# A change to a kernel

A Trainium2 kernel in raw Bass. Each change is traced through the code before it is run; then its result is given, and at the end why.

## The inputs

From the reference program:

~~~python
kernel_name = 'mk_gnn_preln_d4_gnn_r64_a08bd0'
~~~

The reference program's inputs, by name, type and shape:

~~~text
x: float32 [50000, 128]
src: int32 [12500]
dst: int32 [12500]
L0_gnn_W: float32 [128, 128]
L0_gnn_source_scorer: float32 [8, 1, 16]
L0_gnn_target_scorer: float32 [8, 1, 16]
L1_gnn_ctx: float32 [1, 64]
L1_gnn_W1: float32 [128, 128]
L1_gnn_b1: float32 [128]
L1_gnn_W2: float32 [128, 128]
L1_gnn_b2: float32 [128]
L1_gnn_Wg: float32 [64, 128]
L1_gnn_bg: float32 [128]
L1_gnn_Wb: float32 [64, 128]
L2_gnn_W_msg1: float32 [256, 128]
L2_gnn_b_msg1: float32 [128]
L2_gnn_W_msg2: float32 [128, 128]
L2_gnn_b_msg2: float32 [128]
L2_gnn_W_upd1: float32 [256, 128]
L2_gnn_b_upd1: float32 [128]
L2_gnn_W_upd2: float32 [128, 128]
L2_gnn_b_upd2: float32 [128]
L3_gnn_W1: float32 [128, 256]
L3_gnn_b1: float32 [256]
L3_gnn_W2: float32 [256, 128]
L3_gnn_b2: float32 [128]
~~~

## The kernel

This version passes the check below. Parts that the changes do not touch are left out, as marked.

~~~python
import concourse.bass as bass
from concourse import mybir
from contextlib import ExitStack, contextmanager
from collections import namedtuple
def gnn_four_layers(nc, T, out):
    f32, i32, bf16 = mybir.dt.float32, mybir.dt.int32, mybir.dt.bfloat16
    ALU = mybir.AluOpType
    ACT = mybir.ActivationFunctionType
    AX = mybir.AxisListType
    x_in, src_in, dst_in = T["x"], T["src"], T["dst"]
    N, D = x_in.shape
    E = src_in.shape[0]
    H, F = T["L0_gnn_source_scorer"].shape[0], T["L0_gnn_source_scorer"].shape[2]
    P = 125
    TG = 4
    GR = P * TG
    NT, NG = E // P, E // GR
    ND = N // GR
    J = N // H
    NJ = J // P
    GPN = D // F
    GW = D + 2 * H
    FW = H + D
    MW = D + H + 1
# ... lines 25 to 31 left out
    slot_of = dram("slot_of", (N, 1), i32)
# ... lines 33 to 50 left out
    def move(eng, tile, view, sem, store=False):
        for a, z in CUTS:
            if store:
                eng.dma_start(view[a:z], tile[a:z]).then_inc(sem, 16)
            else:
                eng.dma_start(tile[a:z], view[a:z]).then_inc(sem, 16)
    def gather(gp, dst, table, index, limit, sem):
        gp.indirect_dma_start(dst, None, table, bass.IndirectOffsetOnAxis(index, 0), bounds_check=limit,
                              oob_is_err=False).then_inc(sem, 16)
    top = ExitStack()
    with top:
        def sb(name, shape, dt=f32, ctx=top):
            return ctx.enter_context(nc.sbuf_tensor(name, shape, dt))
# ... lines 64 to 76 left out
        w_feat = sb("w_feat", [128, H, GW])
# ... lines 78 to 96 left out
        idx = sb("idx", [128, 6, NT], i32)
        SRC, DST, LAST, SLOT, SRC_SLOT, DST_SLOT = range(6)
# ... lines 99 to 105 left out
        psum = top.enter_context(nc.psum_tensor("psum", [128, 8, 512], f32))
        with phase() as ctx:
# ... lines 108 to 146 left out
            def _(sp):
# ... lines 148 to 189 left out
                sp.dma_start(slot_of.rearrange("(p c) a -> p (c a)", p=P), blank[0:P, :]).then_inc(s_mst, 16)
                sp.wait_ge(s_mst, 16)
            @blk.gpsimd
            def _(gp):
# ... lines 194 to 204 left out
                gp.iota(idx[0:P, SLOT, :], pattern=[[P, NT]], base=0, channel_multiplier=1).then_inc(s_slot, 1)
                gp.wait_ge(s_v, 3 * H + 3)
# ... lines 207 to 212 left out
                def step(ins):
                    steps[0] += 1
                    ins.then_inc(s_v, 1)
                    v.wait_ge(s_v, steps[0])
# ... lines 217 to 263 left out
            def _(pe):
                pe.wait_ge(s_v, 3 * H + 10)
# ... lines 266 to 268 left out
            def _(act):
                act.wait_ge(s_v, 3 * H + 11)
                act.activation(gate[:, :], bg_bc[:, :], ACT.Sigmoid).then_inc(s_sig, 1)
        C = 20
# ... lines 273 to 277 left out
        def start(eng, s, *dma):
            for one in s:
                eng.sem_inc(one, C)
            for many in dma:
                for one in many:
                    eng.sem_inc(one, DONE)
        def before(k):
            return DONE * k + DONE
        def landed(k):
            return DONE * k + 2 * DONE
        def count_one(gp, dst, table, sem):
            gather(gp, dst, table, nowhere[0:P, :], table.shape[0] - 1, sem)
        SL = 5
        SI = NG // SL
        assert NG % SL == 0 and ND % SL == 0
        def in_order(eng, turn, groups=NG):
# ... lines 294 to 314 stand in the diff
        def reused(n):
            return n - SL + 1 + C
        def ln_stats(v, x, ln, s, k):
            for t in range(TG):
                last = v.bn_stats(ln.st[0:P, t, :], x[0:P, t, :])
            last.then_inc(s.st, 1)
            v.wait_ge(s.st, k + 1 + C)
            v.sem_inc(s.hold, 1)
            for t in range(TG):
                last = v.bn_aggr(ln.mv[0:P, t, :], ln.st[0:P, t, :])
            last.then_inc(s.mv, 1)
            v.wait_ge(s.mv, k + 1 + C)
            v.tensor_scalar(ln.var[0:P, :], ln.mv[0:P, :, 1], EPS, None, ALU.add).then_inc(s.var, 1)
        def ln_power(gp, ln, s, k):
            gp.wait_ge(s.var, k + 1 + C)
            gp.sem_inc(s.order, 1)
            gp.tensor_tensor(ln.rstd[0:P, :], ln.var[0:P, :], neghalf[0:P, :], ALU.pow).then_inc(s.rstd, 1)
        def ln_apply(v, x, ln, scale, xn, done):
            for t in range(TG):
                last = v.tensor_scalar(xn[0:P, t, :], x[0:P, t, :], ln.mv[0:P, t, 0:1], scale[0:P, t:t + 1],
                                       ALU.subtract, ALU.mult)
            last.then_inc(done, 1)
        TV = TG // 2
        def ln_apply_first(v, x, ln, xn, done, shifted):
            v.scalar_tensor_tensor(ln.shift[0:P, TV:TG], ln.mv[0:P, TV:TG, 0], -1.0, ln.rstd[0:P, TV:TG],
                                   ALU.mult, ALU.mult).then_inc(shifted, 1)
            for t in range(TV):
                last = v.tensor_scalar(xn[0:P, t, :], x[0:P, t, :], ln.mv[0:P, t, 0:1], ln.rstd[0:P, t:t + 1],
                                       ALU.subtract, ALU.mult)
            last.then_inc(done, 1)
        def ln_apply_rest(act, x, ln, xn, done):
            for t in range(TV, TG):
                last = act.activation(xn[0:P, t, :], x[0:P, t, :], ACT.Identity, bias=ln.shift[0:P, t:t + 1],
                                      scale=ln.rstd[0:P, t:t + 1])
            last.then_inc(done, 1)
        def ln_buffers(ctx, name, n):
# ... lines 351 to 353 left out
            rstd = sb(f"{name}_rstd", [128, n, TG], ctx=ctx)
            shift = sb(f"{name}_shift", [128, n, TG], ctx=ctx)
            Norm = namedtuple("Norm", "st mv var rstd shift")
            return [Norm(st[:, b], mv[:, b], var[:, b], rstd[:, b], shift[:, b]) for b in range(n)]
        def transposes(pe, ps, x):
            for t in range(TG):
                last = pe.transpose(ps[:, t * P:(t + 1) * P], x[0:P, t, :], ident[0:P, 0:P])
            return last
        def rows_times(pe, ps, cols, w, start=True, stop=True):
            for t in range(TG):
                last = pe.matmul(ps[0:P, t * D:(t + 1) * D], cols[:, t * P:(t + 1) * P], w, start=start,
                                 stop=start or (stop and t == TG - 1))
            return last
        def bias_rows(pe, ps, which):
            pe.matmul(ps[0:P, :], ones3[:, 0:P], bias_parts[:, which, :], start=True, stop=False)
        def flat(x):
            return x.rearrange("p t d -> p (t d)")
        def bank(b):
# ... lines 372 to 379 stand in the diff
            hT = sb("f_hT", [128, L, GR], ctx=ctx)
# ... lines 381 to 387 stand in the diff
            d_tgt = dma_counters(ctx, "f_targets_stored", 2)
            d_map, d_xs, d_xst = sem("f_map_written", ctx), sem("f_xsrc_gathered", ctx), sem("f_xsrc_stored", ctx)
            xv = x_in.rearrange("(h j) d -> j h d", h=H)
            tabv = feat_tab.rearrange("(j g) c -> j g c", g=GPN)
            tgtv = tgt_tab.rearrange("(j g) h -> j g h", g=GPN)
            xsv = slots(xsrc_d)
# ... lines 394 to 400 stand in the diff
                        move(sp, xr[:, b], xv[bass.ds((2 * i + j) * P, P), 4 * q:4 * q + 4, :], d_x[b])
# ... lines 402 to 488 stand in the diff
                K = 3
                LAYERS = 2 if taps else 3
                KU = 2 if taps else 4
                R = 5
                NI = groups // L
                TASKS, PRODUCTS = K * L, LAYERS * L
                assert groups % L == 0 and PRODUCTS % R == 0 and PRODUCTS % 2 == 0 and L >= 5
                res = sb(prefix + "_res", [128, L, TG, D], ctx=ctx)
                ln = ln_buffers(ctx, prefix, L)
                xn = sb(prefix + "_xn", [128, L, TG, D], ctx=ctx)
                hT = sb(prefix + "_hT", [128, 2, GR], ctx=ctx)
                uT = sb(prefix + "_uT", [128, R, 2, GR], ctx=ctx)
                hid = sb(prefix + "_hid", [128, L, TG, D], ctx=ctx) if taps else None
                if map_reads:
                    cur = sb(prefix + "_cur", [128, L, 2, TG], i32, ctx=ctx)
                    got = sb(prefix + "_got", [128, L, 2, TG], i32, ctx=ctx)
                    d_got = dma_counters(ctx, prefix + "_slots_read", L)
                s = counters(ctx, prefix, "st mv var rstd order shift xn xa tr hT u uT leaky rows res htr hid cur got")
# ... lines 507 to 522 left out
                def _(sp):
                    with sp.Fori(0, NI) as i:
                        for b in range(L):
                            if taps:
                                sp.wait_ge(s.xn, norm_of(i, b - L) + 1 + C)
                                sp.wait_ge(s.xa, norm_of(i, b - L) + 1 + C)
                            else:
                                sp.wait_ge(d_out[b], before(i))
                            move(sp, res[:, b], src[L * i + b], d_x[b])
                        if taps:
                            for t in range(TASKS + 4):
                                if t < TASKS:
                                    sp.wait_ge(s.xn, norm_of(i, t) + 1 + C)
# ... lines 536 to 541 left out
                    for b in range(L):
                        if taps:
                            sp.wait_ge(d_xn[b], before(K * NI))
                            sp.wait_ge(d_hid[b], before(NI))
                        else:
                            sp.wait_ge(d_out[b], before(NI))
                @blk.vector
                def _(v):
                    start(v, s, d_x, d_out, d_xn, d_hid)
                    with v.Fori(0, NI) as i:
                        for t in range(-1, PRODUCTS + 3):
# ... lines 553 to 560 left out
                            if t + 1 < TASKS:
                                q = t + 1
                                v.wait_ge(s.rstd, norm_of(i, q) + 1 + C)
                                if taps:
                                    v.wait_ge(d_xn[q % L], before(K * i + q // L))
# ... lines 566 to 574 left out
                        for q in range(PRODUCTS + 4, TASKS):
                            v.wait_ge(s.rstd, norm_of(i, q) + 1 + C)
                            v.wait_ge(d_xn[q % L], before(K * i + q // L))
                            ln_apply_first(v, res[:, q % L], ln[q % L], xn[:, q % L], s.xn, s.shift)
                @blk.gpsimd
                def _(gp):
                    with gp.Fori(0, NI) as i:
                        for t in range(TASKS):
# ... lines 583 to 587 left out
                            if t < L:
                                gp.tensor_copy(cur[0:P, b], idx[0:P, SRC:DST + 1, bass.ds(TG * n, TG)]).then_inc(s.cur, 1)
                                gp.wait_ge(s.cur, n + 1 + C)
                                gp.sem_inc(s.order, 1)
# ... lines 592 to 601 left out
                def _(pe):
# ... lines 603 to 605 left out
                    with pe.Fori(0, NI) as i:
                        for t in range(PRODUCTS + 2):
# ... lines 608 to 619 left out
                            if t >= 2:
# ... lines 621 to 625 left out
                                ps = bank(4 + r % 2)
                                bias_rows(pe, ps, BIAS[k])
                                for half, w in enumerate(W_ROW[k]):
                                    last = rows_times(pe, ps, uT[:, r % R, half], w, start=False,
                                                      stop=half == len(W_ROW[k]) - 1)
                                last.then_inc(s.rows, 1)
                                if taps and k == 0:
                                    pe.wait_ge(s.hid, L * i + r - 1 + C)
                                    for c in range(TG):
                                        last = pe.transpose(bank(6 + r % 2)[0:P, c * D:(c + 1) * D],
# ... lines 636 to 669 left out
        LAYERS = range(3)
        CHAIN = 2 * len(LAYERS)
        def node_chain(ctx, prefix, first, groups, banks):
            xin = sb(prefix + "_xin", [128, SL, TG, D], ctx=ctx)
            res = sb(prefix + "_res", [128, SL, TG, D], ctx=ctx)
            xn = sb(prefix + "_xn", [128, len(LAYERS), TG, D], ctx=ctx)
            hT = sb(prefix + "_hT", [128, len(LAYERS), GR], ctx=ctx)
# ... lines 677 to 686 left out
            TR, COL, ROW = banks
# ... lines 688 to 735 left out
            def products(pe, late):
# ... lines 737 to 747 left out
                for k in LAYERS:
                    for i, b, n in late(2 * k + 1):
# ... lines 750 to 754 left out
                        for half, w in enumerate(W_ROW[k]):
                            last = rows_times(pe, bank(ROW[k]), uT[:, k + half], w, start=False,
                                              stop=half == len(W_ROW[k]) - 1)
                        last.then_inc(s[k].rows, 1)
            def evacuations(act, late):
                for k in LAYERS:
                    for i, b, n in late(2 * k + 1):
                        act.wait_ge(s[k].tr, n + 1 + C)
                        act.activation(hT[:, k, :], bank(TR[k])[:, 0:GR], ACT.Relu).then_inc(s[k].hT, 1)
# ... lines 764 to 779 left out
        GROUPS_ALONE = (NG, ND)
        with phase() as ctx:
            groups = GROUPS_ALONE[1] - GROUPS_ALONE[0]
# ... lines 783 to 791 left out
                def step(late):
                    chain.norms(v, late)
                    chain.residuals(v, late)
                    chain.leaky(v, late)
# ... lines 796 to 804 left out
                def step(late):
                    chain.evacuations(act, late)
                    chain.norms_rest(act, late)
# ... lines 808 to 814 left out
        def run_sums(pe, ps, m, sel):
            for t in range(TG):
                last = pe.matmul(ps[:, t * P:(t + 1) * P], m[0:P, t, :], sel[0:P, t * P:(t + 1) * P],
                                 start=True, stop=True)
            return last
        def run_carry(v, ps, sums, s, b, n, tiles=range(TG)):
            for t in tiles:
                before_it = sums[:, b, t * P - 1:t * P] if t else sums[:, (b - 1) % SL, GR - 1:GR]
                v.wait_ge(s.sum, TG * n + t + 1 + C)
                v.scalar_tensor_tensor(sums[:, b, t * P:(t + 1) * P],
                                       same_bc[:, bass.ds(GR * n + t * P, P)], before_it,
                                       ps[:, t * P:(t + 1) * P], ALU.mult, ALU.add).then_inc(s.sum, 1)
        def stage_indices(gp, cur, which, s, n, k=1):
            gp.tensor_copy(cur, idx[0:P, which, tiles(n)]).then_inc(s.cur, 1)
            gp.wait_ge(s.cur, k * (n + 1) + C)
            gp.sem_inc(s.order, 1)
        with phase() as ctx:
            fs = sb("a_fs", [128, SL, TG, FW], ctx=ctx)
            fd = sb("a_fd", [128, SL, TG, H], ctx=ctx)
            xd = sb("a_xd", [128, SL, TG, D], ctx=ctx)
            cur = sb("a_cur", [128, SL, 2, TG], i32, ctx=ctx)
            z = sb("a_z", [128, SL, TG, H], ctx=ctx)
            zn = sb("a_zn", [128, SL, TG, H], ctx=ctx)
            ez = sb("a_ez", [128, SL, TG, H], ctx=ctx)
# ... lines 839 to 842 left out
            rw = sb("a_rw", [128, SL, TG, H], ctx=ctx)
# ... lines 844 to 848 left out
            s = counters(ctx, "a", "cur order z zn ez el w msg ones sel selc tot1 totc rw agg x1 deg dv dvs dvl st mv var rstd sc g1n g1")
# ... lines 850 to 855 left out
            chain = node_chain(ctx, "o", GROUPS_A[0], NG, banks=((2, 3, 2), (4, 4, 4, 4), (5, 6, 7)))
            blk = ctx.enter_context(nc.Block())
            @blk.gpsimd
            def _(gp):
                def step(late):
                    for i, b, n in late(0):
                        gp.wait_ge(s.msg, reused(n))
                        gp.sem_inc(s.order, 1)
                        gp.wait_ge(d_x1[b], before(i))
                        gp.sem_inc(s.order, 1)
                        stage_indices(gp, cur[0:P, b], slice(SRC, DST + 1), s, n)
                        for t in range(TG):
                            gather(gp, fs[0:P, b, t, :], feat_tab, cur[0:P, b, 0, t:t + 1], N - 1, d_fs[b])
                    chain.powers(gp, late, lag=1)
                    for i, b, n in late(0):
                        for t in range(TG):
# ... lines 872 to 878 stand in the diff
                        ln_power(gp, ln[b], s, n)
                staggered(gp, step, CHAIN)
            @blk.vector
            def _(v):
                start(v, s)
                for one in (*d_x1, *d_g1):
                    v.sem_inc(one, DONE)
                v.memset(msg[:, :, :, D + H:MW], 1.0).then_inc(s.ones, 1)
                v.memset(tot[:, :, :, :], 0.0).then_inc(s.ones, 1)
                v.wait_ge(s.ones, 2 + C)
                chain.begin(v)
                def step(late):
# ... lines 891 to 897 stand in the diff
                        v.wait_ge(s.dvl, n + 1 + C)
                        v.tensor_copy(dinv_last[0:P, tiles(n)], deg[0:P, b]).then_inc(s.dvs, 1)
                        v.wait_ge(s.rstd, n + 1 + C)
                        v.tensor_tensor(sc[0:P, b], ln[b].rstd[0:P], deg[0:P, b], ALU.mult).then_inc(s.sc, 1)
                        v.wait_ge(s.sc, n + 1 + C)
                        ln_apply(v, xd[:, b], ln[b], sc[:, b], agg[:, b], s.g1n)
                    for i, b, n in late(0):
                        v.wait_ge(s.tot1, TG * n + C)
                        select(v, dst_f, sel, n).then_inc(s.sel, 1)
                        select(v, carry_f, selc, n).then_inc(s.selc, 1)
                        v.wait_ge(d_fs[b], 16 * TG * (i + 1))
                        v.wait_ge(d_fd[b], 16 * TG * (i + 1))
                        v.tensor_tensor(z[0:P, b], fs[0:P, b, :, 0:H], fd[0:P, b], ALU.add).then_inc(s.z, 1)
                        v.wait_ge(s.z, n + 1 + C)
                        v.tensor_scalar(zn[0:P, b], z[0:P, b], 0.0, None, ALU.min).then_inc(s.zn, 1)
                    for i, b, n in late(1):
                        v.wait_ge(s.totc, TG * (n + 1) + C)
                        v.reciprocal(rw[0:P, b], tot[0:P, b, :, D:D + H]).then_inc(s.rw, 1)
                        v.tensor_scalar(deg[0:P, b], tot[0:P, b, :, D + H], 1.0, 1.0, ALU.add, ALU.max).then_inc(s.deg, 1)
                        v.wait_ge(s.rw, n + 1 + C)
                        v.wait_ge(d_g1[b], before(i))
                        v.tensor_tensor(agg[0:P, b].rearrange("p t (h f) -> p t h f", f=F),
                                        tot[0:P, b, :, 0:D].rearrange("p t (h f) -> p t h f", f=F),
                                        rw[0:P, b].unsqueeze(3).broadcast_to((P, TG, H, F)), ALU.mult).then_inc(s.agg, 1)
# ... lines 922 to 930 left out
                    for i, b, n in late(0):
                        v.wait_ge(s.w, n + 1 + C)
                        v.tensor_tensor(msg[0:P, b, :, 0:D].rearrange("p t (h f) -> p t h f", f=F),
                                        fs[0:P, b, :, H:FW].rearrange("p t (h f) -> p t h f", f=F),
                                        msg[0:P, b, :, D:D + H].unsqueeze(3).broadcast_to((P, TG, H, F)), ALU.mult).then_inc(s.msg, 1)
                    for i, b, n in late(1):
                        v.wait_ge(s.x1, n + 1 + C)
                        ln_stats(v, xd[:, b], ln[b], s, n)
                staggered(v, step, CHAIN)
            @blk.scalar
            def _(act):
                def step(late):
                    chain.evacuations(act, late)
# ... lines 944 to 950 stand in the diff
                        act.wait_ge(s.el, 2 * n + 2 + C)
                        act.activation(msg[0:P, b, :, D:D + H], z[0:P, b], ACT.Exp).then_inc(s.w, 1)
                        for t in range(TG):
                            act.wait_ge(s.tot1, TG * n + t + 1 + C)
                            act.activation(tot[0:P, b, t, :], bank(t % 2)[0:P, 0:MW], ACT.Copy).then_inc(s.totc, 1)
                    chain.norms_rest(act, late)
                staggered(act, step, CHAIN)
            @blk.tensor
            def _(pe):
                def step(late):
                    chain.products(pe, late)
                    for i, b, n in late(0):
                        pe.wait_ge(s.sel, n + 1 + C)
                        pe.wait_ge(s.selc, n + 1 + C)
                        pe.wait_ge(s.msg, n + 1 + C)
                        for t in range(TG):
                            ps = bank(t % 2)[0:P, 0:MW]
                            pe.wait_ge(s.totc, TG * n + t - 1 + C)
                            pe.matmul(ps, sel[0:P, t * P:(t + 1) * P], msg[0:P, b, t, :], start=True, stop=False)
                            pe.wait_ge(s.totc, TG * n + t + C)
                            prev = tot[0:P, b, t - 1, :] if t else tot[0:P, (b - 1) % SL, TG - 1, :]
                            pe.matmul(ps, selc[0:P, t * P:(t + 1) * P], prev, start=False, stop=True).then_inc(s.tot1, 1)
                staggered(pe, step, CHAIN)
            @blk.sync
            def _(sp):
# ... lines 976 to 986 stand in the diff
                    sp.wait_ge(d_g1[b], before(SI))
        def convolution(prefix, first, nb_view, self_view, over_tab, x_view, out_views):
            with phase() as ctx:
                hs = sb(prefix + "_hs", [128, SL, TG, D], ctx=ctx)
                gd = sb(prefix + "_gd", [128, SL, TG, D], ctx=ctx)
                xd = None if first else sb(prefix + "_xd", [128, SL, TG, D], ctx=ctx)
                m = sb(prefix + "_m", [128, SL, TG, D], ctx=ctx)
                sel = sb(prefix + "_sel", [128, SL, GR], ctx=ctx)
                sums = sb(prefix + "_sums", [128, SL, GR], ctx=ctx)
                cur = sb(prefix + "_cur", [128, SL, TG], i32, ctx=ctx)
# ... lines 997 to 1000 left out
                s = counters(ctx, prefix, "cur order sel m ps sum rows u dl leaky o st mv var rstd x")
# ... lines 1002 to 1007 left out
                PS_OUT = SL
                blk = ctx.enter_context(nc.Block())
                @blk.sync
                def _(sp):
                    def turn(i, b, n):
                        sp.wait_ge(s.m, reused(n))
                        move(sp, hs[:, b], nb_view[n], d_hs[b])
                        move(sp, gd[:, b], self_view[n], d_gd[b])
                        if not first:
                            sp.wait_ge(s.u, TG * (n - SL + 1) + C)
                            move(sp, xd[:, b], x_view[n], d_xd[b])
                    in_order(sp, turn)
                @blk.gpsimd
                def _(gp):
                    def step(late):
                        for i, b, n in late(0):
                            gp.wait_ge(d_hs[b], landed(i))
                            gp.sem_inc(s.order, 1)
                            stage_indices(gp, cur[0:P, b], SRC_SLOT, s, n)
                            for t in range(TG):
                                gather(gp, hs[0:P, b, t, :], over_tab, cur[0:P, b, t:t + 1], E - 1, d_ov[b])
                        if not first:
                            for i, b, n in late(5):
                                ln_power(gp, ln[b], s, n)
                    staggered(gp, step, 3 if first else 5)
                @blk.vector
                def _(v):
# ... lines 1035 to 1037 left out
                    def step(late):
                        for i, b, n in late(0):
                            v.wait_ge(s.ps, reused(n))
# ... lines 1041 to 1047 left out
                        for i, b, n in late(3):
# ... lines 1049 to 1052 left out
                            else:
                                v.wait_ge(d_xd[b], landed(i))
                                v.wait_ge(d_u[b], before(i))
                        for i, b, n in late(1):
                            v.wait_ge(s.ps, n + 1 + C)
# ... lines 1058 to 1075 left out
                        if not first:
                            for i, b, n in late(6):
                                v.wait_ge(s.rstd, n + 1 + C)
                                v.wait_ge(d_o[b], before(i))
# ... lines 1080 to 1082 left out
                def _(pe):
                    def step(late):
                        for i, b, n in late(0):
                            pe.wait_ge(s.sel, n + 1 + C)
                            pe.wait_ge(s.m, n + 1 + C)
                            pe.wait_ge(s.sum, TG * (n - SL + 1) + 1 + C)
                            run_sums(pe, bank(b), m[:, b], sel[:, b]).then_inc(s.ps, 1)
                        for i, b, n in late(2):
                            pe.wait_ge(s.sum, TG * (n + 1) + 1 + C)
                            pe.wait_ge(s.u, TG * n + C)
                            rows_times(pe, bank(PS_OUT), sums[:, b], w1[:, :] if first else w2g[:, :]).then_inc(s.rows, 1)
                    staggered(pe, step, 2)
                @blk.scalar
                def _(act):
                    def turn(i, b, n):
                        if first:
# ... lines 1099 to 1101 left out
                            for t in range(TG):
                                last = act.activation(o[0:P, b, t, :], u[0:P, b, t, :], ACT.Copy,
# ... lines 1104 to 1114 left out
        def message_layer():
            with phase() as ctx:
# ... lines 1117 to 1119 left out
                cur = sb("m_cur", [128, SL, 2, TG], i32, ctx=ctx)
# ... lines 1121 to 1140 left out
                    def step(late):
                        for i, b, n in late(0):
                            sp.wait_ge(s.trs, reused(n))
                            move(sp, hs[:, b], hsv[n], d_hs[b])
                        for i, b, n in late(2):
                            sp.wait_ge(d_x3[b], before(i))
                            move(sp, xd[:, b], xdv[n], d_xd[b])
# ... lines 1148 to 1150 left out
                    def step(late):
                        for i, b, n in late(0):
                            gp.wait_ge(d_hs[b], landed(i))
                            gp.sem_inc(s.order, 1)
                            gp.wait_ge(s.trd, reused(n))
                            gp.sem_inc(s.order, 1)
                            stage_indices(gp, cur[0:P, b], slice(SRC_SLOT, DST_SLOT + 1), s, n)
                            for t in range(TG):
                                gather(gp, hs[0:P, b, t, :], tab3, cur[0:P, b, 0, t:t + 1], E - 1, d_ov[b])
                            for t in range(TG):
                                gather(gp, hd[0:P, b, t, :], tab3, cur[0:P, b, 1, t:t + 1], E - 1, d_hd[b])
                        for i, b, n in late(4):
                            ln_power(gp, ln[b], s, n)
# ... lines 1164 to 1232 left out
                    def step(late):
                        for i, b, n in late(5):
                            act.wait_ge(s.gn, n + 1 + C)
                            act.activation(flat(m[0:P, b]), flat(m[0:P, b]), ACT.Relu).then_inc(s.g, 1)
                        for i, b, n in late(2):
                            act.wait_ge(s.u2, n + 1 + C)
                            act.activation(vT[:, b, :], bank(PS_U2)[:, 0:GR], ACT.Silu, bias=bu1_col[:, 0:1]).then_inc(s.w, 1)
                        for i, b, n in late(0):
                            act.wait_ge(s.trs, n + 1 + C)
                            act.activation(sT[:, b, :], bank(PS_S)[:, 0:GR], ACT.Relu).then_inc(s.sT, 1)
                            act.wait_ge(s.trd, n + 1 + C)
                            act.activation(dT[:, b, :], bank(PS_D)[:, 0:GR], ACT.Relu).then_inc(s.dT, 1)
                            act.wait_ge(s.u, n + 1 + C)
                            act.activation(vT[:, b, :], bank(PS_U)[:, 0:GR], ACT.Silu, bias=bm1_col[:, 0:1]).then_inc(s.v, 1)
                        for i, b, n in late(5):
                            act.wait_ge(s.g, n + 1 + C)
                            move(act, m[:, b], t4v[n], d_g[b], store=True)
                            move(act, xd[:, b], x3v[n], d_x3[b], store=True)
# ... lines 1251 to 1254 left out
        def isomorphism_layer():
            with phase() as ctx:
# ... lines 1257 to 1259 left out
                cur = sb("g_cur", [128, SL, TG], i32, ctx=ctx)
# ... lines 1261 to 1264 left out
                hT = sb("g_hT", [128, SL, 2, GR], ctx=ctx)
# ... lines 1266 to 1272 left out
                PS_SUM, PS_H, PS_OUT = 0, 2, 4
                blk = ctx.enter_context(nc.Block())
                @blk.sync
                def _(sp):
                    def turn(i, b, n):
# ... lines 1278 to 1284 left out
                def _(gp):
                    def step(late):
                        for i, b, n in late(0):
                            gp.wait_ge(d_hs[b], landed(i))
                            gp.sem_inc(s.order, 1)
                            stage_indices(gp, cur[0:P, b], SRC_SLOT, s, n)
                            for t in range(TG):
                                gather(gp, hs[0:P, b, t, :], tab4, cur[0:P, b, t:t + 1], E - 1, d_ov[b])
                        for i, b, n in late(3):
                            gp.wait_ge(d_out[b], 16 * TG * i + 16)
                            gp.sem_inc(s.order, 1)
                            gp.tensor_copy(at[0:P, b], idx[0:P, LAST, tiles(n)]).then_inc(s.at, 1)
                            gp.wait_ge(s.at, n + 1 + C)
                            gp.sem_inc(s.order, 1)
                            gp.wait_ge(s.x, n + 1 + C)
                            gp.sem_inc(s.order, 1)
                            for t in range(TG):
                                gp.indirect_dma_start(out, bass.IndirectOffsetOnAxis(at[0:P, b, t:t + 1], 0),
                                                      xd[0:P, b, t, :], None, bounds_check=N - 1,
                                                      oob_is_err=False).then_inc(d_out[b], 16)
# ... lines 1305 to 1314 left out
                    def step(late):
                        for i, b, n in late(0):
                            v.wait_ge(s.ps, reused(n))
                            select(v, dst_f, sel[:, b], n).then_inc(s.sel, 1)
                            v.wait_ge(d_hs[b], landed(i))
                            v.wait_ge(d_gd[b], landed(i))
                            v.wait_ge(d_ov[b], 16 * TG * (i + 1))
                            v.scalar_tensor_tensor(flat(m[0:P, b]), flat(hs[0:P, b]), 0.0, flat(gd[0:P, b]),
                                                   ALU.max, ALU.add).then_inc(s.m, 1)
                            v.wait_ge(s.ps, n + 1 + C)
                            run_carry(v, bank(PS_SUM), sums, s, b, n)
                        for i, b, n in late(1):
                            v.wait_ge(s.rows, n + 1 + C)
                            v.wait_ge(d_xd[b], landed(i))
                            v.tensor_tensor(flat(xd[0:P, b]), flat(xd[0:P, b]), bank(PS_OUT)[0:P], ALU.add).then_inc(s.x, 1)
                    staggered(v, step, 1)
                @blk.tensor
                def _(pe):
                    def step(late):
                        for i, b, n in late(1):
                            pe.wait_ge(s.sum, TG * (n + 1) + 1 + C)
                            for half in range(2):
                                pe.wait_ge(s.h, 2 * n + half - 1 + C)
                                pe.matmul(bank(PS_H + half)[:, 0:GR], w31[:, half * D:(half + 1) * D], sums[:, b, :],
                                          start=True, stop=True).then_inc(s.u, 1)
                        for i, b, n in late(0):
                            pe.wait_ge(s.sel, n + 1 + C)
                            pe.wait_ge(s.m, n + 1 + C)
                            pe.wait_ge(s.sum, TG * n + 1 + C)
                            run_sums(pe, bank(PS_SUM), m[:, b], sel[:, b]).then_inc(s.ps, 1)
                        for i, b, n in late(1):
                            pe.wait_ge(s.x, n + C)
                            bias_rows(pe, bank(PS_OUT), BIAS_32)
                            for half in range(2):
                                pe.wait_ge(s.h, 2 * n + half + 1 + C)
                                last = rows_times(pe, bank(PS_OUT), hT[:, b, half], w32[:, half, :], start=False, stop=half == 1)
                            last.then_inc(s.rows, 1)
                    staggered(pe, step, 1)
                @blk.scalar
                def _(act):
                    def turn(i, b, n):
# ... lines 1356 to 1385 left out
~~~

## The check

Each version is built for the chip and then run in the instruction-level simulator with its race detector on. The run must end, and the outputs must be finite and agree with the reference within bounds. A version can fail by a data race, a semaphore race, a deadlock, NaN or inf, wrong values, a read of memory that it has not written, or a refusal by the build. The simulator fills memory that was never written with NaN and refuses most reads of bytes that still belong to an earlier tile.

## Change 1, to the kernel above

~~~diff
--- before.py
+++ after.py
@@ -294,21 +294,21 @@
             with eng.Fori(0, groups // SL) as i:
                 for b in range(SL):
                     turn(i, b, SL * i + b)
-        def staggered(eng, step, most, groups=NG):
+        def staggered(eng, step, most, groups=NG, size=SL):
             def run(i, t, turn=None):
                 def late(k):
-                    c, b = divmod(t - k, SL)
-                    if turn is None or 0 <= SL * (turn + c) + b < groups:
-                        yield i + c, b, SL * (i + c) + b
+                    c, b = divmod(t - k, size)
+                    if turn is None or 0 <= size * (turn + c) + b < groups:
+                        yield i + c, b, size * (i + c) + b
                 step(late)
-            whole = groups // SL
-            peeled = min(whole, -(-most // SL))
+            whole = groups // size
+            peeled = min(whole, -(-most // size))
             for turn in range(peeled):
-                for t in range(SL):
+                for t in range(size):
                     run(turn, t, turn)
             if whole > peeled:
                 with eng.Fori(peeled, whole) as i:
-                    for t in range(SL):
+                    for t in range(size):
                         run(i, t)
             for t in range(most):
                 run(whole, t, whole)
@@ -372,8 +372,8 @@
             return psum[:, b, :]
         with phase() as ctx:
             L = 4
-            NI = NJ // 2
-            assert NI == NG
+            UNITS = NJ * 2
+            assert UNITS // L == NG
             xr = sb("f_x", [128, L, TG, D], ctx=ctx)
             ln = ln_buffers(ctx, "f", L)
             xn = sb("f_xn", [128, L, TG, D], ctx=ctx)
@@ -381,7 +381,8 @@
             tab = sb("f_tab", [128, 2, GPN, FW], ctx=ctx)
             tgt = sb("f_tgt", [128, 2, GPN, H], ctx=ctx)
             xs = sb("f_xs", [128, TG, D], ctx=ctx)
-            cur = sb("f_cur", [128, 4, TG], i32, ctx=ctx)
+            cur_src = sb("f_cur_src", [128, TG], i32, ctx=ctx)
+            cur_map = sb("f_cur_map", [128, 2, TG], i32, ctx=ctx)
             s = counters(ctx, "f", "st mv var rstd order xn tr hT mm feat score cur")
             d_x = dma_counters(ctx, "f_x_loaded", L)
             d_tab = dma_counters(ctx, "f_table_stored", 2)
@@ -394,7 +395,7 @@
             blk = ctx.enter_context(nc.Block())
             @blk.sync
             def _(sp):
-                with sp.Fori(0, NI) as i:
+                with sp.Fori(0, NG) as i:
                     for b in range(L):
                         j, q = b // 2, b % 2
                         sp.wait_ge(s.xn, L * i + b + 1 - L + C)
@@ -402,87 +403,94 @@
                     sp.wait_ge(d_xs, 16 * TG * (i + 1))
                     move(sp, xs, xsv[i], d_xst, store=True)
                 for b in range(2):
-                    sp.wait_ge(d_tab[b], before(NI))
-                    sp.wait_ge(d_tgt[b], before(NI))
-                sp.wait_ge(d_xst, before(NI))
+                    sp.wait_ge(d_tab[b], before(NG))
+                    sp.wait_ge(d_tgt[b], before(NG))
+                sp.wait_ge(d_xst, before(NG))
             @blk.vector
             def _(v):
                 start(v, s, d_x, d_tab, d_tgt, [d_xst])
-                with v.Fori(0, NI) as i:
-                    for b in range(L):
+                def step(late):
+                    for i, b, n in late(2):
+                        v.wait_ge(s.rstd, n + 1 + C)
+                        v.wait_ge(s.tr, n + 1 - L + C)
+                        ln_apply(v, xr[:, b], ln[b], ln[b].rstd, xn[:, b], s.xn)
+                    for i, b, n in late(0):
                         v.wait_ge(d_x[b], landed(i))
-                        ln_stats(v, xr[:, b], ln[b], s, L * i + b)
-                    for b in range(L):
-                        v.wait_ge(s.rstd, L * i + b + 1 + C)
-                        v.wait_ge(s.tr, L * i + b + 1 - L + C)
-                        ln_apply(v, xr[:, b], ln[b], ln[b].rstd, xn[:, b], s.xn)
+                        ln_stats(v, xr[:, b], ln[b], s, n)
+                staggered(v, step, 2, UNITS, L)
             @blk.tensor
             def _(pe):
-                with pe.Fori(0, NI) as i:
-                    for b in range(L + 1):
-                        if b < L:
-                            pe.wait_ge(s.xn, L * i + b + 1 + C)
-                            pe.wait_ge(s.hT, L * i + b - 1 + C)
-                            transposes(pe, bank(b % 2), xn[:, b]).then_inc(s.tr, 1)
-                        if b >= 1:
-                            n, q = L * i + b - 1, (b - 1) % 2
-                            pe.wait_ge(s.hT, n + 1 + C)
-                            pe.wait_ge(s.score, n - 1 + C)
-                            for h in range(4):
-                                last = pe.matmul(psum[0:P, 2 + 2 * q + h // 2, h % 2 * 256:h % 2 * 256 + GW],
-                                                 hT[:, b - 1, h * P:(h + 1) * P], w_feat[:, 4 * q + h, :],
-                                                 start=True, stop=True)
-                            last.then_inc(s.mm, 1)
+                def step(late):
+                    for i, b, n in late(0):
+                        pe.wait_ge(s.xn, n + 1 + C)
+                        pe.wait_ge(s.hT, n - 1 + C)
+                        transposes(pe, bank(b % 2), xn[:, b]).then_inc(s.tr, 1)
+                    for i, b, n in late(1):
+                        q = b % 2
+                        pe.wait_ge(s.hT, n + 1 + C)
+                        pe.wait_ge(s.score, n - 1 + C)
+                        for h in range(4):
+                            last = pe.matmul(psum[0:P, 2 + 2 * q + h // 2, h % 2 * 256:h % 2 * 256 + GW],
+                                             hT[:, b, h * P:(h + 1) * P], w_feat[:, 4 * q + h, :],
+                                             start=True, stop=True)
+                        last.then_inc(s.mm, 1)
+                staggered(pe, step, 1, UNITS, L)
             @blk.scalar
             def _(act):
-                with act.Fori(0, NI) as i:
-                    for b in range(L + 1):
-                        if b < L:
-                            act.wait_ge(s.tr, L * i + b + 1 + C)
-                            act.wait_ge(s.mm, L * i + b + 1 - L + C)
-                            act.activation(hT[:, b, :], bank(b % 2)[:, 0:GR], ACT.Relu).then_inc(s.hT, 1)
-                        if b >= 1:
-                            n, j, q = L * i + b - 1, (b - 1) // 2, (b - 1) % 2
-                            if q == 0:
-                                act.wait_ge(d_tab[j], before(i))
-                                act.wait_ge(d_tgt[j], before(i))
-                            act.wait_ge(s.mm, n + 1 + C)
-                            ps = psum[0:P, 2 + 2 * q:4 + 2 * q, :].rearrange("p a (h c) -> p (a h) c", h=2)
-                            act.activation(
-                                tab[0:P, j, :, H:FW].rearrange("p g (h f) -> p h g f", f=F)[:, 4 * q:4 * q + 4],
-                                ps[:, :, 0:D].rearrange("p h (g f) -> p h g f", f=F), ACT.Copy).then_inc(s.feat, 1)
-                            act.activation(
-                                tab[0:P, j, :, 4 * q:4 * q + 4].rearrange("p g h -> p h g"),
-                                ps[:, :, D + H:GW], ACT.Copy).then_inc(s.feat, 1)
-                            act.activation(
-                                tgt[0:P, j, :, 4 * q:4 * q + 4].rearrange("p g h -> p h g"),
-                                ps[:, :, D:D + H], ACT.Copy).then_inc(s.score, 1)
-                            if q == 1:
-                                act.wait_ge(s.feat, 2 * n + 2 + C)
-                                act.wait_ge(s.score, n + 1 + C)
-                                move(act, tab[:, j], tabv[bass.ds((2 * i + j) * P, P), :, :], d_tab[j], store=True)
-                                move(act, tgt[:, j], tgtv[bass.ds((2 * i + j) * P, P), :, :], d_tgt[j], store=True)
+                def step(late):
+                    for i, b, n in late(0):
+                        act.wait_ge(s.tr, n + 1 + C)
+                        act.wait_ge(s.mm, n + 1 - L + C)
+                        act.activation(hT[:, b, :], bank(b % 2)[:, 0:GR], ACT.Relu).then_inc(s.hT, 1)
+                    for i, b, n in late(1):
+                        j, q = b // 2, b % 2
+                        if q == 0:
+                            act.wait_ge(d_tab[j], before(i))
+                            act.wait_ge(d_tgt[j], before(i))
+                        act.wait_ge(s.mm, n + 1 + C)
+                        ps = psum[0:P, 2 + 2 * q:4 + 2 * q, :].rearrange("p a (h c) -> p (a h) c", h=2)
+                        act.activation(
+                            tab[0:P, j, :, H:FW].rearrange("p g (h f) -> p h g f", f=F)[:, 4 * q:4 * q + 4],
+                            ps[:, :, 0:D].rearrange("p h (g f) -> p h g f", f=F), ACT.Copy).then_inc(s.feat, 1)
+                        act.activation(
+                            tab[0:P, j, :, 4 * q:4 * q + 4].rearrange("p g h -> p h g"),
+                            ps[:, :, D + H:GW], ACT.Copy).then_inc(s.feat, 1)
+                        act.activation(
+                            tgt[0:P, j, :, 4 * q:4 * q + 4].rearrange("p g h -> p h g"),
+                            ps[:, :, D:D + H], ACT.Copy).then_inc(s.score, 1)
+                        if q == 1:
+                            act.wait_ge(s.feat, 2 * n + 2 + C)
+                            act.wait_ge(s.score, n + 1 + C)
+                            move(act, tab[:, j], tabv[bass.ds((2 * i + j) * P, P), :, :], d_tab[j], store=True)
+                            move(act, tgt[:, j], tgtv[bass.ds((2 * i + j) * P, P), :, :], d_tgt[j], store=True)
+                staggered(act, step, 1, UNITS, L)
             @blk.gpsimd
             def _(gp):
+                def step(late):
+                    for i, b, n in late(0):
+                        if b == 0:
+                            gp.wait_ge(d_xst, before(i))
+                            gp.sem_inc(s.order, 1)
+                            gp.tensor_copy(cur_src[0:P, :], idx[0:P, SRC, bass.ds(TG * i, TG)]).then_inc(s.cur, 1)
+                            gp.wait_ge(s.cur, 2 * i + 1 + C)
+                            gp.sem_inc(s.order, 1)
+                        if b == 2:
+                            gp.wait_ge(d_map, 16 * TG * i + 16)
+                            gp.sem_inc(s.order, 1)
+                            gp.tensor_copy(cur_map[0:P, :, :], idx[0:P, LAST:SLOT + 1, bass.ds(TG * i, TG)]).then_inc(s.cur, 1)
+                            gp.wait_ge(s.cur, 2 * i + 2 + C)
+                            gp.sem_inc(s.order, 1)
+                        for t in range(2 * b % TG, 2 * b % TG + 2):
+                            if b < 2:
+                                gather(gp, xs[0:P, t, :], x_in, cur_src[0:P, t:t + 1], N - 1, d_xs)
+                            else:
+                                gp.indirect_dma_start(slot_of, bass.IndirectOffsetOnAxis(cur_map[0:P, 0, t:t + 1], 0),
+                                                      cur_map[0:P, 1, t:t + 1], None, bounds_check=N - 1,
+                                                      oob_is_err=False).then_inc(d_map, 16)
+                    for i, b, n in late(1):
+                        ln_power(gp, ln[b], s, n)
                 count_one(gp, xs[0:P, 0, :], x_in, d_map)
-                with gp.Fori(0, NI) as i:
-                    gp.wait_ge(d_xst, before(i))
-                    gp.sem_inc(s.order, 1)
-                    gp.wait_ge(d_map, 16 * TG * i + 16)
-                    gp.sem_inc(s.order, 1)
-                    gp.tensor_copy(cur[0:P, :, :], idx[0:P, 0:4, bass.ds(TG * i, TG)]).then_inc(s.cur, 1)
-                    gp.wait_ge(s.cur, i + 1 + C)
-                    gp.sem_inc(s.order, 1)
-                    for t in range(TG):
-                        gather(gp, xs[0:P, t, :], x_in, cur[0:P, SRC, t:t + 1], N - 1, d_xs)
-                        if t % 2 == 1:
-                            ln_power(gp, ln[t // 2], s, L * i + t // 2)
-                    for t in range(TG):
-                        gp.indirect_dma_start(slot_of, bass.IndirectOffsetOnAxis(cur[0:P, LAST, t:t + 1], 0),
-                                              cur[0:P, SLOT, t:t + 1], None, bounds_check=N - 1,
-                                              oob_is_err=False).then_inc(d_map, 16)
-                        if t % 2 == 1:
-                            ln_power(gp, ln[2 + t // 2], s, L * i + 2 + t // 2)
+                staggered(gp, step, 1, UNITS, L)
                 gp.wait_ge(d_map, 16 * TG * NG + 16)
         def row_chain(prefix, src, groups, L, dst=None, taps=None, map_reads=False):
             with phase() as ctx:
@@ -872,7 +880,7 @@
                             gather(gp, fd[0:P, b, t, :], tgt_tab, cur[0:P, b, 1, t:t + 1], N - 1, d_fd[b])
                         for t in range(TG):
                             gather(gp, xd[0:P, b, t, :], x_in, cur[0:P, b, 1, t:t + 1], N - 1, d_xd[b])
-                    for i, b, n in late(2):
+                    for i, b, n in late(3):
                         gp.wait_ge(s.deg, n + 1 + C)
                         gp.sem_inc(s.order, 1)
                         gp.tensor_tensor(dv[0:P, b], deg[0:P, b], neghalf[0:P, :], ALU.pow).then_inc(s.dv, 1)
@@ -891,7 +899,7 @@
                     chain.norms(v, late)
                     chain.residuals(v, late)
                     chain.leaky(v, late)
-                    for i, b, n in late(3):
+                    for i, b, n in late(4):
                         v.wait_ge(s.dv, n + 1 + C)
                         v.tensor_copy(dinv[0:P, tiles(n)], dv[0:P, b]).then_inc(s.dvs, 1)
                         v.tensor_tensor(deg[0:P, b], dv[0:P, b], islast[0:P, tiles(n)], ALU.mult).then_inc(s.dvl, 1)
@@ -944,7 +952,7 @@
                     for i, b, n in late(0):
                         act.wait_ge(s.zn, n + 1 + C)
                         act.activation(ez[0:P, b], zn[0:P, b], ACT.Exp).then_inc(s.ez, 1)
-                    for i, b, n in late(3):
+                    for i, b, n in late(4):
                         act.wait_ge(s.g1n, n + 1 + C)
                         act.activation(flat(agg[0:P, b]), flat(agg[0:P, b]), ACT.Relu).then_inc(s.g1, 1)
                     for i, b, n in late(0):
@@ -976,11 +984,11 @@
                 def step(late):
                     for i, b, n in late(0):
                         chain.load(sp, i, b, n)
-                    for i, b, n in late(3):
+                    for i, b, n in late(4):
                         sp.wait_ge(s.g1, n + 1 + C)
                         move(sp, xd[:, b], x1v[n], d_x1[b], store=True)
                         move(sp, agg[:, b], t1v[n], d_g1[b], store=True)
-                staggered(sp, step, 3)
+                staggered(sp, step, 4)
                 chain.stored(sp)
                 for b in range(SL):
                     sp.wait_ge(d_x1[b], before(SI))
~~~

### Trace

1. The diff, hunk by hunk.
 - `staggered` gains `size=SL`, replacing `SL` throughout. Callers that omit it are unaltered.
 - First phase: `NI` goes, and `UNITS = NJ * 2` with `UNITS // L == NG`.
 - Index tile `cur` [128,4,TG] becomes `cur_src` [128,TG] and `cur_map` [128,2,TG].
 - SP: only the loop bound is renamed.
 - VectorE: a stagger over `UNITS`, normalise at `late(2)`, statistics at `late(0)`. It uses `xr`, `ln`, `xn`, `d_x`, `s.rstd`, `s.tr`, `s.xn`.
 - TensorE and ScalarE: stagger with lag 1. They use banks 0 and 1 for transposes, 2 to 5 for products, plus `hT`, `tab`, `tgt`.
 - GpSimd: gathers at b=0,1, map scatters at b=2,3, powers at `late(1)`. The waits on `d_xst` and `d_map` are split.
 - Attention phase: powers go from `late(2)` to `late(3)`; dependent VectorE, ScalarE and SP blocks go from `late(3)` to `late(4)`; SP's tail grows from 3 to 4.

2. `staggered` with size 4. The assertion follows from the old one: NJ//2 = NG, and NJ*2 = 4*NG when NJ is even; an odd NJ would give (4*NG+2)//4 = NG, a leftover pair ignored before as well. So `whole` = NG, and `peeled` = 1 for most = 1 or 2. Turn 0, t=0: `late(2)` gives divmod(-2,4) = (-1,2), 4*(-1)+2 = -2, skipped. Turn 0, t=2: unit 0. Turn 5, t=1: `late(2)` gives i=4, b=3, n=19. Tail on VectorE: t=0 gives unit 4NG-2 and t=1 gives 4NG-1, while `late(0)` is filtered. Every unit is visited once.

3. Can statistics of unit n overwrite `xr` or `ln[b]` still used by n-4? SP loads after `sp.wait_ge(s.xn, L * i + b + 1 - L + C)`, so n-4 has been normalised. VectorE waits `d_x[b]` before its statistics, which chains that completion to the new writes of `st`, `mv`, `var`. GpSimd's new `rstd` follows `s.var` of n, hence also follows those reads. Both tiles are protected through the load.

4. Does the VectorE/GpSimd loop close? At VectorE step 6, normalising unit 4 needs `s.rstd` 5+C, from GpSimd step 5; that needs `s.var` 5+C from VectorE step 4. GpSimd step 4 also waits for `d_xst` of turn 0, which needs four gathers (steps 0 and 1) and SP's four loads. The loads of turn 0 need only the initial C. In turn i, SP's fourth load needs xn of unit 4i-1, done at VectorE step 4i+1 with the power from GpSimd step 4i. Step 4i is passed once store i-1 is done, which rests on earlier units only. No cycle.

5. PE and ACT. PE step n transposes n into bank n%2 after `pe.wait_ge(s.hT, n - 1 + C)`, meaning unit n-2 is evacuated. It then runs products n-1 after hT n. ACT step n evacuates n, then waits `s.mm` n for unit n-1. PE issues transposes n before products n-1, so ACT's order is fed. `hT[:, b]` is rewritten after `s.mm` n-3, so n-4 has been consumed. Product banks 2,3 or 4,5 wait on `s.score` for unit n-2, whose evacuations precede that increment on ScalarE, a strict FIFO queue in the Trainium skill's PSUM page.
 At the last turn, tail t=0 runs unit 4NG-1 (b=3, j=1, q=1): its stores go out and SP waits `before(NG)`. `tab[j]` reuse waits `d_tab[j]` and `d_tgt[j]` with the right turn, since `late(1)` returns i for b=0 at t=1 and for b=2 at t=3.

6. GpSimd indices. `2 * b % TG` is 0,2,0,2, so b=0,1 gather rows 0..3 and b=2,3 scatter 0..3. `s.cur` goes 2i+1 then 2i+2, matching both waits. `idx[LAST:SLOT+1]` fills planes 0 and 1 as used. `cur_src` is rewritten after `d_xst`, which follows `d_xs` of the previous turn. `cur_map` is rewritten after `d_map` reaches 64i+16, all earlier scatters. The new tiles total 48 bytes against 64 before.

7. A wait moved: previously `d_map >= 16` stood before the first gather; now it stands at b=2. `count_one(gp, xs[0:P, 0, :], x_in, d_map)` names `xs[0:P,0,:]` as destination, and at turn 0, b=0, a gather into the same row follows with only `d_xst` waited for. Is that a WAW race? The Trainium skill's DMA page says two DMAs through one engine are not ordered, so no order may be claimed from the queue. What bytes does `count_one` write? Its index is `nowhere`, with limit `table.shape[0] - 1` and `oob_is_err=False`. The fill of `nowhere` is left out; its name and use mean every row is beyond the limit. The kernel relies on such rows leaving the destination alone: `hs` is loaded, then overlaid by a gather with `E - 1`. So no byte should be written, and SP's store of `xs`, which waits on `d_xs` alone, has no conflicting write either. The residue is a detector that charges the whole declared destination. The passing code keeps several scatters to `slot_of` in flight in one turn with nothing between them, which shows that detector does not charge every declared target of an indirect transfer; it does not prove the gather side.

8. Semaphore view of that: at turn 0 `d_map >= 16` still sees only `count_one`'s 16 before the first scatter. At turn 1 it is 80 = 16+64. Final wait is 64*NG+16. Each target is the full sum issued so far.

9. Attention phase. Unit n: deg and statistics at VectorE step n+1, powers at GpSimd n+3, use at VectorE n+4, ReLU at ACT n+4, store at SP n+4. Reuse of slot b is unit n+5: its gathers at GpSimd n+5 wait `d_x1[b]`, and `deg`, `agg`, `ln` are rewritten at VectorE step n+6. Can GpSimd n+5 hold up what it waits for? The store needs rstd from GpSimd n+3 and VectorE n+4, whose `late(0)` needs only gathers n+4. SP's step n+4 first runs `chain.load`, whose waits, like those in `chain.norms` and `chain.powers`, are left out; the printed lines show no cycle. SP tail 4 reaches unit NG-1 at t=3, and CHAIN = 6 covers the others.

10. Weighing. Loops, counts, banks and slots close. The riskiest access is the first gather into `xs` beside `count_one`, closed physically by out-of-range rows not being written under `oob_is_err=False`; a data-race report by declared footprint is the main way to fail, with a chain deadlock behind left-out lines next. The forecast is a pass, with moderate confidence.

Verdict before the run: it passes the check (chance of passing: 60 in 100).

### Result

The version failed with a data race.

~~~text
RaceCondition: Single-core race (core 0)
WRITE(f_xs) without proper synchronization with prior op WRITE(f_xs) that updates f_map_written to 16, but this WRITE only waited on f_map_written >= 0. Both are SDMA packets (numbered per (queue, engine) ring, over the whole run, in the order their producers registered them): prior is packets on SWDGE queue 0 (qPoolDynamic) engines 0,1,2,3,4 (#0 on engine 0); current is packets on SWDGE queue 0 (qPoolDynamic) engines 5,6,7,8,9 (#1 on engine 0): the two DMAs spray these bytes over their engines differently (or the simulator does not know which engine moves which byte of one of them, as for a D [cut]
Prior Instruction I-900 :  PL DMACopy out=[dt.float32@f_xs_set:[[512, 125], [1, 128]]] in=[dt.float32@in_x_set:[[128, 50000], [1, 128]], dt.int32@nowhere_set:[[1, 125], [1, 1]], R[Pool_val_49999_898]] queue=qPoolDynamic mode=Copy oob_is_err=False cce_op=AluOpType.bypass single_packet=False ant_dge_precooked=False  update:S[f_map_written]+=16
Current Instruction I-908 :  PL DMACopy out=[dt.float32@f_xs_set:[[512, 125], [1, 128]]] in=[dt.float32@in_x_set:[[128, 50000], [1, 128]], dt.int32@f_cur_src_set:[[4, 125], [1, 1]], R[Pool_val_49999_906]] queue=qPoolDynamic mode=Copy oob_is_err=False cce_op=AluOpType.bypass single_packet=False ant_dge_precooked=False  update:S[f_xsrc_gathered]+=16
~~~

## Trying a fix

Step 7 names the pair: prior I-900 is `count_one`, raising `f_map_written` to 16; current I-908 is the first gather into `f_xs`, waiting for 0. The message is cut. Moving the `d_map` wait to `b == 2` exposed it; one wait after `count_one`, the only printed call, suffices.

~~~diff
--- before.py
+++ after.py
@@ -491,4 +491,6 @@
                         ln_power(gp, ln[b], s, n)
                 count_one(gp, xs[0:P, 0, :], x_in, d_map)
+                gp.wait_ge(d_map, 16)
+                gp.sem_inc(s.order, 1)
                 staggered(gp, step, 1, UNITS, L)
                 gp.wait_ge(d_map, 16 * TG * NG + 16)
~~~

GpSimd now waits for the full 16 of `count_one` before any gather into `xs`, so both writes are ordered whichever engines carry them. Later gathers follow `d_xst`. No total of `d_map` changes: its only earlier increment is the 16 itself, and scatters come after the wait. The extra `s.order` increment meets no printed wait. The main risk is a fault that this early stop hid, likeliest in the attention phase, where the chain's waits are left out. Chance of passing: 80 in 100.

The patched version passed the check.

The run confirms that a wait for the full 16 cures the fault, though the patched version was not run on a chip. The order is real, not a silencing. It gives up only the overlap of `count_one` with GpSimd's first steps; the split index tiles and the later `d_map` wait at `b == 2` stay.

## Why change 1 failed

The deciding rule is on the Trainium skill's DMA page: two DMAs that write the same bytes are ordered by a wait for the earlier one's full completion count, not by sharing a queue or an engine. Before the change, `gp.wait_ge(d_map, 16 * TG * i + 16)` stood ahead of the gathers and supplied that wait at i = 0.

Harm on a chip is unclear and not run. If every `nowhere` index is out of bounds and such rows write nothing, which the code suggests but does not print, the final bytes would be unaffected.

The trace in hindsight. Step 7 found the exact pair and the lost wait, then argued them closed by out-of-range rows, leaving as a residue a detector that charges the declared destination; that residue is what failed. Its word on SP's store of `xs` rested on the same rows. Against it the step cited the scatters to `slot_of` that fly together in the passing code. Those choose their DRAM rows by index, while `count_one` names a fixed destination, `xs[0:P, 0, :]`; the step itself noted that they prove nothing about gathers.

The removed hunk was the evidence: its wait equals 16 at i = 0, exactly the increment of `count_one`. Step 10 repeated the closure, though it rightly named a data-race report by declared footprint as the main way to fail. Step 8's count holds, but it checked only the waits before the scatters and at the end.

Step 2 also erred in an aside: with an odd NJ the tail would not ignore the leftover pair, since `late(0)` yields any unit below `groups`. That has no part in this failure. Step 9 leaves out that VectorE's `late(0)` also waits for `s.tot1` and `s.w`, not only for gathers; the patched run ended, so no deadlock came of it.

To carry over. When a wait on a DMA's semaphore is moved later, list every access it used to precede, by DMA or by engine, and compare its bytes with those that the awaited DMA reads and writes, counting the declared destination of a dummy gather meant to write nothing. Do not close two writes of the same fixed destination by assumed index values or by a shared queue; find a wait that orders the later one behind the earlier DMA's completion.
